# Batched Gram lower-triangle kernel: the transposing and packing of each group of batches moved into the matmul loop of the next group, with doubled product and output buffers and a separate path for the last group

A Trainium2 kernel in raw Bass, reviewed for correctness before it was run.

## The reference

~~~python
import numpy as np
import jax
import jax.numpy as jnp
def _softmax(x, axis=-1):
    return jax.nn.softmax(x, axis=axis)
def _gelu(x):
    return jax.nn.gelu(x, approximate=True)
def _silu(x):
    return jax.nn.silu(x)
def _sigmoid(x):
    return jax.nn.sigmoid(x)
def _layernorm(x, axis=-1, eps=1e-05):
    m = jnp.mean(x, axis=axis, keepdims=True)
    v = jnp.var(x, axis=axis, keepdims=True)
    return (x - m) / jnp.sqrt(v + eps)
def _scatter_add(tgt, idx, src, axis=0):
    return tgt.at[idx].add(src)
def _segment_sum(src, seg, n):
    return jax.ops.segment_sum(src, seg, n)
kernel_name = 'mk_rec_standalone_d1_rec_r8_078547'
def setup_inputs(seed: int=0):
    np.random.seed(seed)
    _w = jnp.asarray
    def _rec_inputs():
        import jax
        import jax.numpy as jnp
        _rk = jax.random.key(seed)
        r_inputs = -4.11716e-05 + 1 * jax.random.normal(jax.random.fold_in(_rk, 1), (2048, 64, 256), jnp.float32)
        return r_inputs
    r_inputs = _rec_inputs()
    def _L0_rec_setup():
        import jax, jax.numpy as jnp
        import numpy as np
        B, N, D = (1024, 64, 256)
        key = jax.random.key(seed)
        inputs = jax.random.normal(key, (B, N, D), dtype=jnp.float32)
        return {'inputs': inputs}
    _L0_rec_all = _L0_rec_setup()
    _L0_rec_in = {k: v for k, v in _L0_rec_all.items() if k in ()}
    del _L0_rec_all
    return {'r_inputs': r_inputs}
def reference(r_inputs):
    import jax
    import jax.numpy as jnp
    def _L0_rec_ref(inputs):
        import jax, jax.numpy as jnp
        import numpy as np
        B, N, D = (1024, 64, 256)
        Z = jnp.einsum('bnd,bmd->bnm', inputs, inputs)
        n = inputs.shape[1]
        li, lj = jnp.tril_indices(n, k=-1)
        return Z[:, li, lj]
    y = _L0_rec_ref(r_inputs)
    return y
_drawn_inputs = setup_inputs
def setup_inputs(seed=0):
    import zlib
    import numpy as np
    out = dict(_drawn_inputs(seed))
    spreads = {}
    factors = {}
    for name, (base, spread) in spreads.items():
        noise = np.random.default_rng([zlib.crc32(name.encode()), seed]).standard_normal(out[name].shape)
        drawn = base * np.exp(spread * noise) if base else spread * noise
        out[name] = jnp.asarray(drawn.astype(out[name].dtype))
    for name, factor in factors.items():
        out[name] = (out[name] * factor).astype(out[name].dtype)
    return out
~~~

## The kernel before

This version passed the check below.

~~~python
from contextlib import ExitStack
import concourse.bass as bass
from concourse import mybir
F32 = mybir.dt.float32
NOT_EQUAL = mybir.AluOpType.not_equal
PARTS = 128
HALF = PARTS // 2
BLOCK = 32
QUADRANTS = PARTS // BLOCK
SIDES = 2
def first_column(i):
    return i * (i - 1) // 2
def gram_lower_triangle(nc: bass.Bass, x: bass.AP, y: bass.AP):
    BATCHES, ROWS, DIM = x.shape
    PACKED = y.shape[1]
    JOINED = ROWS // BLOCK
    CHUNKS = DIM // BLOCK
    SLOTS = 2
    TILE = QUADRANTS * SIDES * SLOTS
    PER_SIDE = QUADRANTS * SLOTS
    GROUP = SIDES * PARTS
    TILES = GROUP // TILE
    GROUPS = BATCHES // GROUP
    IN_RING = 8
    TURNED_RING = 2
    SETS = 2
    BANKS = 4
    BANK_ROWS = 4
    PART_ROWS = BANKS * BANK_ROWS
    PARTS_OF_TRIANGLE = ROWS // PART_ROWS
    ARRAY_TILES = QUADRANTS * SIDES
    AHEAD = TURNED_RING
    GIVEN_BY_TILES = TILES // SETS
    GIVEN_A_GROUP = GIVEN_BY_TILES + 2 * (PARTS_OF_TRIANGLE // SETS)
    x_pairs = x.rearrange("b (i r) d -> (b i) (r d)", r=JOINED)
    with ExitStack() as stack:
        def sbuf(name, shape):
            return stack.enter_context(nc.sbuf_tensor(name, shape, F32))
        def semaphore(name):
            return stack.enter_context(nc.semaphore(name))
        x_in = sbuf("x_in", [PARTS, IN_RING, SIDES * SLOTS, JOINED * DIM])
        x_turned = sbuf("x_turned", [PARTS, TURNED_RING, SIDES * SLOTS, CHUNKS, ROWS])
        products = sbuf("products", [PARTS, ROWS, PARTS])
        packed_rows = sbuf("packed_rows", [PARTS, SIDES, PACKED])
        identity = sbuf("identity", [PARTS, PARTS])
        bank_sets = [stack.enter_context(nc.psum_tensor(f"bank_set{s}", [PARTS, BANKS, 2 * BANK_ROWS, ROWS], F32))
                     for s in range(SETS)]
        loaded = [semaphore(f"loaded{k}") for k in range(IN_RING)]
        turned = semaphore("turned")
        multiplied = semaphore("multiplied")
        given_back = [semaphore(f"set_given_back{s}") for s in range(SETS)]
        unpaired = semaphore("unpaired")
        stored = semaphore("stored")
        zeroed = semaphore("zeroed")
        identity_ready = semaphore("identity_ready")
        block = stack.enter_context(nc.Block())
        def rows_of(part, packer):
            first = part * PART_ROWS + packer * (PART_ROWS // 2)
            return range(max(1, first), first + PART_ROWS // 2)
        def pack(engine, copy, packer, group, part):
            engine.wait_ge(unpaired, group * PARTS_OF_TRIANGLE + (part + 1))
            for i in rows_of(part, packer):
                at = i % PART_ROWS
                row = bank_sets[part % SETS][:, at // BANK_ROWS].rearrange("p (r s) j -> p r s j", s=SIDES)
                last = copy(packed_rows[:, :, first_column(i):first_column(i) + i],
                            row[:, at % BANK_ROWS, :, 0:i])
            last.then_inc(given_back[part % SETS], 1)
        @block.sync
        def _(sync):
            with sync.Fori(0, BATCHES // (TILE * IN_RING)) as lap:
                for k in range(IN_RING):
                    sync.wait_ge(turned, lap * IN_RING + (k + 1))
                    first = (lap * IN_RING + k) * (TILE * BLOCK)
                    sync.dma_start(x_in[:, k], x_pairs[bass.ds(first, TILE * BLOCK)].rearrange(
                        "(k p) e -> p k e", p=PARTS)).then_inc(loaded[k], 16)
        @block.gpsimd
        def _(pool):
            pool.sem_inc(turned, IN_RING)
            pool.sem_inc(multiplied, TURNED_RING * ARRAY_TILES)
            pool.sem_inc(given_back[0], 1)
            pool.sem_inc(given_back[1], 1)
            pool.sem_inc(stored, 1)
            nc.gpsimd.memset(identity[:], 0.0).then_inc(zeroed, 1)
            pool.wait_ge(zeroed, 1)
            nc.gpsimd.affine_select(
                out=identity[:], in_=identity[:], compare_op=NOT_EQUAL, fill=1.0, base=0, pattern=[[-1, PARTS]],
                channel_multiplier=1).then_inc(identity_ready, 1)
        @block.vector
        def _(dve):
            def turn(group, t):
                k = t % IN_RING
                laps = TILES // IN_RING
                dve.wait_ge(loaded[k], (group * laps + t // IN_RING + 1) * 16)
                dve.wait_ge(multiplied, (group * TILES + (t + 1)) * ARRAY_TILES)
                nc.vector.transpose(
                    x_turned[:, t % TURNED_RING].rearrange("p k c (i r) -> p k r c i", r=JOINED),
                    x_in[:, k].rearrange("p k (r c d) -> p k r c d", r=JOINED, c=CHUNKS)).then_inc(turned, 1)
            def pack_group(group):
                dve.wait_ge(stored, group * (SIDES * 16) + 1)
                for part in range(PARTS_OF_TRIANGLE):
                    pack(dve, nc.vector.tensor_copy, 1, group, part)
            for t in range(AHEAD):
                turn(0, t)
            with dve.Fori(0, GROUPS - 1) as group:
                for t in range(AHEAD, TILES + AHEAD):
                    turn(group, t)
                pack_group(group)
            for t in range(AHEAD, TILES):
                turn(GROUPS - 1, t)
            pack_group(GROUPS - 1)
        @block.tensor
        def _(pe):
            def multiply(group, q, s):
                pe.wait_ge(given_back[s], group * GIVEN_A_GROUP + q + 1)
                pe.wait_ge(turned, group * TILES + q * SETS + (IN_RING + s + 1))
                for slot in range(SLOTS):
                    for c in range(CHUNKS):
                        for g in range(QUADRANTS):
                            for side in range(SIDES):
                                rows = x_turned[g * BLOCK:(g + 1) * BLOCK, s, side * SLOTS + slot, c, :]
                                done = nc.tensor.matmul(
                                    bank_sets[s][side * HALF:(side + 1) * HALF, g, slot, :], rows, rows,
                                    start=c == 0, stop=c == CHUNKS - 1)
                                if slot == SLOTS - 1 and c == CHUNKS - 1:
                                    done.then_inc(multiplied, 1)
            def unpair(group, part):
                s = part % SETS
                if part == 0:
                    for other in range(SETS):
                        pe.wait_ge(given_back[other], group * GIVEN_A_GROUP + (GIVEN_BY_TILES + 1))
                elif part >= SETS:
                    pe.wait_ge(given_back[s], group * GIVEN_A_GROUP + (GIVEN_BY_TILES + 2 * (part // SETS) + 1))
                for i in range(max(1, part * PART_ROWS), (part + 1) * PART_ROWS):
                    at = i % PART_ROWS
                    last = nc.tensor.transpose(
                        bank_sets[s][:, at // BANK_ROWS].rearrange("p (r s) j -> p r (s j)", s=SIDES)[:, at % BANK_ROWS],
                        products[:, i, :], identity[:])
                last.then_inc(unpaired, 1)
            pe.wait_ge(identity_ready, 1)
            with pe.Fori(0, GROUPS) as group:
                with pe.Fori(0, TILES // SETS) as q:
                    for s in range(SETS):
                        multiply(group, q, s)
                for part in range(PARTS_OF_TRIANGLE):
                    unpair(group, part)
        @block.scalar
        def _(act):
            def keep(group, q, s):
                act.wait_ge(multiplied, (group * TILES + q * SETS + (TURNED_RING + s + 1)) * ARRAY_TILES)
                nc.scalar.copy(
                    products[:, :, bass.ds((q * SETS + s) * PER_SIDE, PER_SIDE)].rearrange(
                        "p i (b g) -> p i b g", g=QUADRANTS),
                    bank_sets[s][:, :, 0:SLOTS, :].rearrange("p g b i -> p i b g")).then_inc(given_back[s], 1)
            def store(group):
                for s in range(SETS):
                    act.wait_ge(given_back[s], group * GIVEN_A_GROUP + (GIVEN_A_GROUP + 1))
                rows = y[bass.ds(group * GROUP, GROUP)].rearrange("(t s u) c -> s t u c", s=SIDES, u=PER_SIDE)
                for side in range(SIDES):
                    act.dma_start(rows[side], packed_rows[:, side, :]).then_inc(stored, 16)
            with act.Fori(0, GROUPS) as group:
                with act.Fori(0, TILES // SETS) as q:
                    for s in range(SETS):
                        keep(group, q, s)
                act.wait_ge(stored, group * (SIDES * 16) + 1)
                for part in range(PARTS_OF_TRIANGLE):
                    pack(act, nc.scalar.copy, 0, group, part)
                store(group)
            act.wait_ge(stored, GROUPS * (SIDES * 16) + 1)
def kernel(r_inputs):
    import numpy as np
    from concourse import bacc
    from concourse.bass_utils import run_bass_kernel_spmd
    x = np.ascontiguousarray(r_inputs)
    batches, rows, _ = x.shape
    nc = bacc.Bacc("TRN2", target_bir_lowering=False, num_devices=1)
    x_dram = nc.dram_tensor("x_dram", x.shape, F32, kind="ExternalInput").ap()
    y_dram = nc.dram_tensor("y_dram", (batches, rows * (rows - 1) // 2), F32, kind="ExternalOutput").ap()
    gram_lower_triangle(nc, x_dram, y_dram)
    result = run_bass_kernel_spmd(nc, [{"x_dram": x}], core_ids=[0])
    return result.results[0]["y_dram"]
~~~

## The change

The earlier version finished all matmuls of a 256-batch group, then stopped to transpose and pack its triangle. This version spreads that work over the next group's eight tile pairs. In each pair GpSimd stages eight product rows in SBUF, TensorE transposes them into the unused slots of bank set 1, and ScalarE packs them beside its usual evacuation. Products and packed rows get two halves that alternate by group. The last group is unpaired in four parts, packed by ScalarE and VectorE together and stored in column slices.

~~~diff
--- before.py
+++ after.py
@@ -15,105 +15,123 @@
     PACKED = y.shape[1]
     JOINED = ROWS // BLOCK
     CHUNKS = DIM // BLOCK
     SLOTS = 2
-    TILE = QUADRANTS * SIDES * SLOTS
-    PER_SIDE = QUADRANTS * SLOTS
+    PER_QUADRANT = SIDES * SLOTS
+    TILE = QUADRANTS * PER_QUADRANT
+    TILES = BATCHES // TILE
+    PER_SIDE = TILE // SIDES
     GROUP = SIDES * PARTS
-    TILES = GROUP // TILE
     GROUPS = BATCHES // GROUP
+    GROUP_TILES = GROUP // TILE
     IN_RING = 8
-    TURNED_RING = 2
     SETS = 2
     BANKS = 4
-    BANK_ROWS = 4
-    PART_ROWS = BANKS * BANK_ROWS
-    PARTS_OF_TRIANGLE = ROWS // PART_ROWS
+    BANK_SLOTS = 8
     ARRAY_TILES = QUADRANTS * SIDES
-    AHEAD = TURNED_RING
-    GIVEN_BY_TILES = TILES // SETS
-    GIVEN_A_GROUP = GIVEN_BY_TILES + 2 * (PARTS_OF_TRIANGLE // SETS)
+    PAIRS = TILES // SETS
+    GROUP_PAIRS = GROUP_TILES // SETS
+    PAIR_ROWS = ROWS // GROUP_PAIRS
+    BANK_ROWS = PAIR_ROWS // BANKS
+    LAST_PARTS = 4
+    LAST_ROWS = ROWS // LAST_PARTS
+    LAST_BANK_ROWS = LAST_ROWS // BANKS
+    STEP = 2
     x_pairs = x.rearrange("b (i r) d -> (b i) (r d)", r=JOINED)
     with ExitStack() as stack:
         def sbuf(name, shape):
             return stack.enter_context(nc.sbuf_tensor(name, shape, F32))
         def semaphore(name):
             return stack.enter_context(nc.semaphore(name))
-        x_in = sbuf("x_in", [PARTS, IN_RING, SIDES * SLOTS, JOINED * DIM])
-        x_turned = sbuf("x_turned", [PARTS, TURNED_RING, SIDES * SLOTS, CHUNKS, ROWS])
-        products = sbuf("products", [PARTS, ROWS, PARTS])
-        packed_rows = sbuf("packed_rows", [PARTS, SIDES, PACKED])
+        x_in = sbuf("x_in", [PARTS, IN_RING, PER_QUADRANT, JOINED * DIM])
+        x_turned = sbuf("x_turned", [PARTS, SETS, PER_QUADRANT, CHUNKS, ROWS])
+        products = sbuf("products", [PARTS, 2 * ROWS, PARTS])
+        packed_rows = sbuf("packed_rows", [PARTS, 2, SIDES, PACKED])
+        staged_rows = sbuf("staged_rows", [PARTS, PAIR_ROWS, PARTS])
         identity = sbuf("identity", [PARTS, PARTS])
-        bank_sets = [stack.enter_context(nc.psum_tensor(f"bank_set{s}", [PARTS, BANKS, 2 * BANK_ROWS, ROWS], F32))
+        bank_sets = [stack.enter_context(nc.psum_tensor(f"bank_set{s}", [PARTS, BANKS, BANK_SLOTS, ROWS], F32))
                      for s in range(SETS)]
         loaded = [semaphore(f"loaded{k}") for k in range(IN_RING)]
-        turned = semaphore("turned")
-        multiplied = semaphore("multiplied")
+        turned = [semaphore(f"turned{s}") for s in range(SETS)]
         given_back = [semaphore(f"set_given_back{s}") for s in range(SETS)]
+        multiplied = [semaphore(f"multiplied{s}") for s in range(SETS)]
         unpaired = semaphore("unpaired")
-        stored = semaphore("stored")
+        last_unpaired = semaphore("last_unpaired")
+        last_packed = [semaphore("last_packed_by_scalar"), semaphore("last_packed_by_vector")]
+        stored = [semaphore(f"stored{b}") for b in range(2)]
         zeroed = semaphore("zeroed")
         identity_ready = semaphore("identity_ready")
         block = stack.enter_context(nc.Block())
-        def rows_of(part, packer):
-            first = part * PART_ROWS + packer * (PART_ROWS // 2)
-            return range(max(1, first), first + PART_ROWS // 2)
-        def pack(engine, copy, packer, group, part):
-            engine.wait_ge(unpaired, group * PARTS_OF_TRIANGLE + (part + 1))
-            for i in rows_of(part, packer):
-                at = i % PART_ROWS
-                row = bank_sets[part % SETS][:, at // BANK_ROWS].rearrange("p (r s) j -> p r s j", s=SIDES)
-                last = copy(packed_rows[:, :, first_column(i):first_column(i) + i],
-                            row[:, at % BANK_ROWS, :, 0:i])
-            last.then_inc(given_back[part % SETS], 1)
+        def pack_row(copy, group, i, bank, slot, s):
+            return copy(packed_rows[:, group % 2, :, first_column(i):first_column(i) + i],
+                        bank_sets[s][:, bank, slot:slot + SIDES, 0:i])
+        def pack_last(engine, copy, packer):
+            group = GROUPS - 1
+            banks = range(packer * (BANKS // 2), (packer + 1) * (BANKS // 2))
+            engine.wait_ge(stored[group % 2], group // 2 * (SIDES * 16))
+            for part in range(LAST_PARTS):
+                engine.wait_ge(last_unpaired, part + 1)
+                for bank in banks:
+                    for r in range(LAST_BANK_ROWS):
+                        i = part * LAST_ROWS + bank * LAST_BANK_ROWS + r
+                        if i > 0:
+                            last = pack_row(copy, group, i, bank, r * SIDES, part % SETS)
+                last.then_inc(last_packed[packer], 1)
         @block.sync
         def _(sync):
-            with sync.Fori(0, BATCHES // (TILE * IN_RING)) as lap:
-                for k in range(IN_RING):
-                    sync.wait_ge(turned, lap * IN_RING + (k + 1))
-                    first = (lap * IN_RING + k) * (TILE * BLOCK)
-                    sync.dma_start(x_in[:, k], x_pairs[bass.ds(first, TILE * BLOCK)].rearrange(
-                        "(k p) e -> p k e", p=PARTS)).then_inc(loaded[k], 16)
+            for t in range(TILES):
+                k = t % IN_RING
+                if t >= IN_RING:
+                    sync.wait_ge(turned[t % SETS], ((t - IN_RING) // SETS + 2) * STEP)
+                sync.dma_start(x_in[:, k], x_pairs[t * TILE * BLOCK:(t + 1) * TILE * BLOCK].rearrange(
+                    "(k p) e -> p k e", p=PARTS)).then_inc(loaded[k], 16)
+            group = GROUPS - 1
+            rows = y[group * GROUP:(group + 1) * GROUP].rearrange("(t s u) c -> s t u c", s=SIDES, u=PER_SIDE)
+            for part in range(LAST_PARTS):
+                for packer in range(2):
+                    sync.wait_ge(last_packed[packer], part + 1)
+                columns = slice(first_column(max(1, part * LAST_ROWS)), first_column((part + 1) * LAST_ROWS))
+                for side in range(SIDES):
+                    sync.dma_start(rows[side, :, :, columns], packed_rows[:, group % 2, side, columns]).then_inc(
+                        stored[group % 2], 16)
+            for b in range(2):
+                sync.wait_ge(stored[b], ((GROUPS - 1 - b) // 2 + (1 if b != group % 2 else LAST_PARTS)) * (SIDES * 16))
         @block.gpsimd
         def _(pool):
-            pool.sem_inc(turned, IN_RING)
-            pool.sem_inc(multiplied, TURNED_RING * ARRAY_TILES)
-            pool.sem_inc(given_back[0], 1)
-            pool.sem_inc(given_back[1], 1)
-            pool.sem_inc(stored, 1)
+            for s in range(SETS):
+                pool.sem_inc(turned[s], STEP)
+                pool.sem_inc(given_back[s], 2 * STEP)
             nc.gpsimd.memset(identity[:], 0.0).then_inc(zeroed, 1)
             pool.wait_ge(zeroed, 1)
             nc.gpsimd.affine_select(
                 out=identity[:], in_=identity[:], compare_op=NOT_EQUAL, fill=1.0, base=0, pattern=[[-1, PARTS]],
                 channel_multiplier=1).then_inc(identity_ready, 1)
+            for pair in range(GROUP_PAIRS, PAIRS):
+                group = pair // GROUP_PAIRS - 1
+                first_row = group % 2 * ROWS + pair % GROUP_PAIRS * PAIR_ROWS
+                if pair % GROUP_PAIRS == 0:
+                    for s in range(SETS):
+                        pool.wait_ge(given_back[s], (pair + 2) * STEP - s * (STEP // 2))
+                if pair > GROUP_PAIRS:
+                    pool.wait_ge(unpaired, pair - GROUP_PAIRS)
+                nc.gpsimd.tensor_copy(staged_rows[:], products[:, first_row:first_row + PAIR_ROWS, :]).then_inc(
+                    given_back[1], STEP // 2)
         @block.vector
         def _(dve):
-            def turn(group, t):
-                k = t % IN_RING
-                laps = TILES // IN_RING
-                dve.wait_ge(loaded[k], (group * laps + t // IN_RING + 1) * 16)
-                dve.wait_ge(multiplied, (group * TILES + (t + 1)) * ARRAY_TILES)
+            for t in range(TILES):
+                k, s, pair = t % IN_RING, t % SETS, t // SETS
+                dve.wait_ge(loaded[k], (t // IN_RING + 1) * 16)
+                if pair > 0:
+                    dve.wait_ge(multiplied[s], pair * ARRAY_TILES)
                 nc.vector.transpose(
-                    x_turned[:, t % TURNED_RING].rearrange("p k c (i r) -> p k r c i", r=JOINED),
-                    x_in[:, k].rearrange("p k (r c d) -> p k r c d", r=JOINED, c=CHUNKS)).then_inc(turned, 1)
-            def pack_group(group):
-                dve.wait_ge(stored, group * (SIDES * 16) + 1)
-                for part in range(PARTS_OF_TRIANGLE):
-                    pack(dve, nc.vector.tensor_copy, 1, group, part)
-            for t in range(AHEAD):
-                turn(0, t)
-            with dve.Fori(0, GROUPS - 1) as group:
-                for t in range(AHEAD, TILES + AHEAD):
-                    turn(group, t)
-                pack_group(group)
-            for t in range(AHEAD, TILES):
-                turn(GROUPS - 1, t)
-            pack_group(GROUPS - 1)
+                    x_turned[:, s].rearrange("p k c (i r) -> p k r c i", r=JOINED),
+                    x_in[:, k].rearrange("p k (r c d) -> p k r c d", r=JOINED, c=CHUNKS)).then_inc(turned[s], STEP)
+            pack_last(dve, nc.vector.tensor_copy, 1)
         @block.tensor
         def _(pe):
-            def multiply(group, q, s):
-                pe.wait_ge(given_back[s], group * GIVEN_A_GROUP + q + 1)
-                pe.wait_ge(turned, group * TILES + q * SETS + (IN_RING + s + 1))
+            def multiply(step, s):
+                pe.wait_ge(given_back[s], step)
+                pe.wait_ge(turned[s], step)
                 for slot in range(SLOTS):
                     for c in range(CHUNKS):
                         for g in range(QUADRANTS):
                             for side in range(SIDES):
@@ -121,52 +139,75 @@
                                 done = nc.tensor.matmul(
                                     bank_sets[s][side * HALF:(side + 1) * HALF, g, slot, :], rows, rows,
                                     start=c == 0, stop=c == CHUNKS - 1)
                                 if slot == SLOTS - 1 and c == CHUNKS - 1:
-                                    done.then_inc(multiplied, 1)
-            def unpair(group, part):
+                                    done.then_inc(multiplied[s], 1)
+            def unpair(out, row):
+                return nc.tensor.transpose(out.rearrange("p s j -> p (s j)"), row, identity[:])
+            first = 2 * STEP
+            last_of_first_group = first + GROUP_PAIRS * STEP
+            with pe.Fori(first, last_of_first_group, STEP) as step:
+                for s in range(SETS):
+                    multiply(step, s)
+            pe.wait_ge(identity_ready, 1)
+            with pe.Fori(last_of_first_group, first + PAIRS * STEP, STEP) as step:
+                for s in range(SETS):
+                    multiply(step, s)
+                for w in range(PAIR_ROWS):
+                    slot = SLOTS + w % BANK_ROWS * SIDES
+                    last = unpair(bank_sets[1][:, w // BANK_ROWS, slot:slot + SIDES], staged_rows[:, w])
+                last.then_inc(unpaired, 1)
+            group = GROUPS - 1
+            for part in range(LAST_PARTS):
                 s = part % SETS
                 if part == 0:
                     for other in range(SETS):
-                        pe.wait_ge(given_back[other], group * GIVEN_A_GROUP + (GIVEN_BY_TILES + 1))
+                        pe.wait_ge(given_back[other], first + PAIRS * STEP - other * (STEP // 2))
                 elif part >= SETS:
-                    pe.wait_ge(given_back[s], group * GIVEN_A_GROUP + (GIVEN_BY_TILES + 2 * (part // SETS) + 1))
-                for i in range(max(1, part * PART_ROWS), (part + 1) * PART_ROWS):
-                    at = i % PART_ROWS
-                    last = nc.tensor.transpose(
-                        bank_sets[s][:, at // BANK_ROWS].rearrange("p (r s) j -> p r (s j)", s=SIDES)[:, at % BANK_ROWS],
-                        products[:, i, :], identity[:])
-                last.then_inc(unpaired, 1)
-            pe.wait_ge(identity_ready, 1)
-            with pe.Fori(0, GROUPS) as group:
-                with pe.Fori(0, TILES // SETS) as q:
-                    for s in range(SETS):
-                        multiply(group, q, s)
-                for part in range(PARTS_OF_TRIANGLE):
-                    unpair(group, part)
+                    for packed in last_packed:
+                        pe.wait_ge(packed, part - SETS + 1)
+                for w in range(LAST_ROWS):
+                    if part * LAST_ROWS + w > 0:
+                        slot = w % LAST_BANK_ROWS * SIDES
+                        last = unpair(bank_sets[s][:, w // LAST_BANK_ROWS, slot:slot + SIDES],
+                                      products[:, group % 2 * ROWS + part * LAST_ROWS + w])
+                last.then_inc(last_unpaired, 1)
         @block.scalar
         def _(act):
-            def keep(group, q, s):
-                act.wait_ge(multiplied, (group * TILES + q * SETS + (TURNED_RING + s + 1)) * ARRAY_TILES)
-                nc.scalar.copy(
-                    products[:, :, bass.ds((q * SETS + s) * PER_SIDE, PER_SIDE)].rearrange(
+            def keep(pair, s):
+                group, in_group = pair // GROUP_PAIRS, pair % GROUP_PAIRS * SETS + s
+                act.wait_ge(multiplied[s], (pair + 1) * ARRAY_TILES)
+                return nc.scalar.copy(
+                    products[:, group % 2 * ROWS:(group % 2 + 1) * ROWS,
+                             in_group * PER_SIDE:(in_group + 1) * PER_SIDE].rearrange(
                         "p i (b g) -> p i b g", g=QUADRANTS),
-                    bank_sets[s][:, :, 0:SLOTS, :].rearrange("p g b i -> p i b g")).then_inc(given_back[s], 1)
+                    bank_sets[s][:, :, 0:SLOTS, :].rearrange("p g b i -> p i b g"))
             def store(group):
-                for s in range(SETS):
-                    act.wait_ge(given_back[s], group * GIVEN_A_GROUP + (GIVEN_A_GROUP + 1))
-                rows = y[bass.ds(group * GROUP, GROUP)].rearrange("(t s u) c -> s t u c", s=SIDES, u=PER_SIDE)
+                rows = y[group * GROUP:(group + 1) * GROUP].rearrange("(t s u) c -> s t u c", s=SIDES, u=PER_SIDE)
                 for side in range(SIDES):
-                    act.dma_start(rows[side], packed_rows[:, side, :]).then_inc(stored, 16)
-            with act.Fori(0, GROUPS) as group:
-                with act.Fori(0, TILES // SETS) as q:
-                    for s in range(SETS):
-                        keep(group, q, s)
-                act.wait_ge(stored, group * (SIDES * 16) + 1)
-                for part in range(PARTS_OF_TRIANGLE):
-                    pack(act, nc.scalar.copy, 0, group, part)
-                store(group)
-            act.wait_ge(stored, GROUPS * (SIDES * 16) + 1)
+                    act.dma_start(rows[side], packed_rows[:, group % 2, side]).then_inc(stored[group % 2], 16)
+            for pair in range(PAIRS):
+                keep(pair, 0).then_inc(given_back[0], STEP)
+                group = pair // GROUP_PAIRS - 1
+                first_row = pair % GROUP_PAIRS * PAIR_ROWS
+                if group < 0:
+                    keep(pair, 1).then_inc(given_back[1], STEP if pair < GROUP_PAIRS - 1 else STEP // 2)
+                    continue
+                if first_row == 0 and group > 0:
+                    act.wait_ge(given_back[0], (pair + 3) * STEP)
+                    store(group - 1)
+                if first_row == 0 and group >= 2:
+                    act.wait_ge(stored[group % 2], group // 2 * (SIDES * 16))
+                act.wait_ge(unpaired, pair - GROUP_PAIRS + 1)
+                keep(pair, 1)
+                for w in range(PAIR_ROWS):
+                    if first_row + w > 0:
+                        last = pack_row(nc.scalar.copy, group, first_row + w, w // BANK_ROWS,
+                                        SLOTS + w % BANK_ROWS * SIDES, 1)
+                last.then_inc(given_back[1], STEP // 2)
+            act.wait_ge(given_back[1], (PAIRS + 2) * STEP - STEP // 2)
+            store(GROUPS - 2)
+            pack_last(act, nc.scalar.copy, 0)
 def kernel(r_inputs):
     import numpy as np
     from concourse import bacc
     from concourse.bass_utils import run_bass_kernel_spmd
~~~

## The check

The check is the build for the chip, then a run in the instruction-level simulator with its race detector on. The run must end, and the outputs must be finite and agree with the reference within bounds. The ways it can end:

A. it passes
B. a data race: two accesses to the same memory (SBUF, PSUM or DRAM) that nothing orders, a PSUM bank conflict among them
C. a semaphore race: a wait that different increments can meet, or an increment or clear that is not ordered with a wait and can change what the wait sees
D. deadlock or hang: instructions wait on each other for ever, whether the build finds the cycle, the simulator stops, or the run times out
E. NaN or inf turns up in an output or on the way
F. wrong values: finite, but they differ from the reference by more than the check allows
G. a read of memory that was never written or still holds another tile's data, or an access out of bounds
H. the build refuses the kernel: no space, an operand or instruction that the hardware rules do not allow, or a check of the builder such as low-precision accumulation
I. the chip stops the program with an error

## The review, before the run

Numbers used: TILES=128, PAIRS=64, GROUP_PAIRS=8, GROUPS=8, PAIR_ROWS=8, BANK_ROWS=2, ARRAY_TILES=8, STEP=2.

**`given_back[1]`, with two incrementers.**
- It starts at 4. Pairs 0..6 add 2 and pair 7 adds 1, giving 19.
- GpSimd's wait at pair 8 is `(pair + 2) * STEP - s * (STEP // 2)` = 19. Its copy makes 20, which is `step` for pair 8.
- Afterwards each step needs one increment from ScalarE's last pack and one from GpSimd's next copy. Pair 9 needs 22 = 20 + 1 + 1.
- Neither engine can run ahead. GpSimd's next copy waits on `unpaired`, ScalarE's next pack too, and TensorE signals that only after passing its own wait.
- At pair 16 GpSimd wants 35 = 19 + 8 + 8. The final total is 19 + 56 + 56 = 131, which both ScalarE and TensorE wait for.

**`given_back[0]`.** It is 4 + 2 per pair. GpSimd's 20 at pair 8, ScalarE's `(pair + 3) * STEP` after its own `keep(pair, 0)`, and the final 132 all match.

**`turned[s]`.**
- The pool's initial +2 is no longer ordered before VectorE's first +2.
- TensorE's first wait is 4, so it needs both. VectorE's second increment on that set needs `multiplied[s]` >= 8, hence that wait.
- Sync's `((t - IN_RING) // SETS + 2) * STEP` is 4 at t=8 and 6 at t=10, exactly the transpose that freed the slot.

**`products` halves.** GpSimd reads the half of group G-1 during group G. ScalarE rewrites it at the first pair of G+1. The last copy reaches ScalarE through `given_back[1]`, TensorE and `unpaired`, so the overwrite is ordered.

**`staged_rows`.** One buffer. GpSimd waits for `unpaired >= pair - GROUP_PAIRS` before overwriting. TensorE reads after `multiply(step, 1)` has waited for the copy.

**PSUM.**
- Set 1 holds matmul results in slots 0..1 and transposes in slots 2..5. From pair 8 on, ScalarE's loop touches that set only after `unpaired`, so there it never reads beside a TensorE write.
- The transposes follow completed accumulation groups. The PSUM page says `first_mm` clears written-bits, not data, so slots 0..1 survive.
- The next `multiply` on the set waits for the last pack.
- In the tail, ScalarE reads banks 0..1 and VectorE banks 2..3. TensorE reuses a set only after both `last_packed` counts.

**`packed_rows` and stores.**
- Reuse waits are 32, 64 and 96, matching two 16-count DMAs per stored group.
- `pack_last` waits for `stored[1]` >= 96, from groups 1, 3 and 5, on both engines. Sync adds to that semaphore only after both have packed, so its increments cannot meet that wait.
- Final waits are 128 for buffer 0 and (3+4)*32 = 224 for buffer 1; both equal the increments.
- Partial stores read columns 0..120, 120..496, 496..1128 and 1128..2016 while later parts write other columns.

**Same-engine order.** `keep(pair, 1)` in later groups signals only through the last pack. The older `pack` also let its last copy signal for the earlier ones.

**Indices and space.**
- Transposes and packs agree on bank `w // BANK_ROWS` and slot `SLOTS + w % BANK_ROWS * SIDES`. The tail uses up to slot 7 of 8.
- Row 0 is never packed. All 2016 columns and 128 product columns are written.
- SBUF is 180 KiB per partition; the SBUF page puts usable space near 208 KiB. PSUM is exactly full at 16 KiB.
- Arithmetic is unchanged apart from an fp32 copy.

**Hang.** Pair 8 proceeds from ScalarE's pair 7, to GpSimd, to TensorE, to ScalarE. No cycle appears there, at group boundaries or in the tail.

**Least trust.** `then_inc(turned[s], STEP)` increments by 2 from a compute instruction; the skill overview speaks of compute semaphores stepping by 1. The earlier code already used `sem_inc` with larger amounts, which makes a refusal unlikely. Next is the unwaited step from row-tiled matmuls to full-array transposes in the same banks, which relies on TensorE's program order.

A 0.82, B 0.05, C 0.04, D 0.02, E 0.01, F 0.01, G 0.01, H 0.03, I 0.01
Forecast: A

## The result

The version passed the check. It also gave the right result on a Trainium2 chip.

## Why

No earlier try and no run with a part left out is shown. The explanation is the counts in the code, with a passing simulator run under the race detector and a right chip result. Every slip below is not run.

**`given_back[1]` fed by two engines.** The pool starts it at 4. ScalarE adds 2 for pairs 0 to 6 and 1 for pair 7, through `STEP if pair < GROUP_PAIRS - 1 else STEP // 2`, which gives 19. GpSimd's first copy makes 20, the `step` of pair 8.

From there each TensorE step needs one increment from ScalarE's last pack and one from GpSimd's next copy. Both engines first wait on `unpaired`, so neither can supply the other's share.
- If pair 7 added a full `STEP`, ScalarE alone would reach 20. TensorE could then read `staged_rows` before GpSimd's first copy.
- Without `pool.wait_ge(unpaired, pair - GROUP_PAIRS)`, the copies for pairs 9 and 10 could raise the count to 22. TensorE could start pair 9 on set 1 with ScalarE's pack of pair 8 still pending.

**`staged_rows`, one buffer.** The same `unpaired` wait keeps GpSimd from overwriting rows that TensorE still reads. The transposes follow `multiply(step, 1)`, whose `given_back` wait includes the copy.

**Set 1 in PSUM.** Matmul results use slots 0 and 1, and transposes use slots 2 to 5. From pair 8 on, ScalarE's loop reads both kinds only after `act.wait_ge(unpaired, pair - GROUP_PAIRS + 1)`. From then on, TensorE returns to the set for the next pair only after `last.then_inc(given_back[1], STEP // 2)`, which the last pack carries. If `keep(pair, 1)` gave the set back instead, the next matmuls could land while rows were still being packed.

**Two halves of `products`.** GpSimd starts a group at 20 and 19 at pair 8, and at 36 and 35 at pair 16. These are the totals after the previous group's last `keep` on each set; from pair 16 on, set 1's total also needs the packs that follow that `keep`. ScalarE rewrites a half one group later, after `unpaired` has shown that TensorE used the last staged rows. With one half, ScalarE would overwrite rows that GpSimd had not yet staged.

**`packed_rows` and the stores.** For a buffer that was stored before, ScalarE waits for `group // 2 * (SIDES * 16)`, which is 32, 64 or 96. Before `store(group - 1)` it waits for `(pair + 3) * STEP` on `given_back[0]`. That count is reached by its own `keep(pair, 0)`, which it issues after the packs. In `pack_last`, both packers wait for 96 on `stored[1]`, and sync adds to it only after both have packed a part.

**The last group.** TensorE starts at 132 on set 0 and 131 on set 1, the full totals. ScalarE packs banks 0 and 1 while VectorE packs banks 2 and 3. TensorE takes a set again only after both `last_packed` counts. Waiting for one packer would expose the other's banks.

**Input side.** The initial `turned[s]` increment of 2 cannot be replaced by VectorE's second one. That second increment needs `multiplied[s]` at 8, and TensorE's first multiply needs `turned[s]` at 4.

Several ScalarE copies carry no increment, and a later one on the same engine signals for them. The runs show that this was accepted here. They do not show how much margin it has, or which of the waits are stronger than needed.

## On a chip

A simulator pass leaves open whether real engine timing respects the orders that no semaphore states, such as the unsignalled `keep(pair, 1)` finishing before the last pack that signals for it. The reported chip run gave the right result, which supports this version but does not measure the margin. This rests on the code and that reported run; no other chip measurement of this kernel is shown.

## The review in hindsight

The review was right, and the count of `given_back[1]` decided it: "Neither engine can run ahead. GpSimd's next copy waits on `unpaired`, ScalarE's next pack too". Adding up 19, 20, 22, 35 and 131 showed that each wait needs every earlier increment. On this semaphore that closes early starts and counts that are never reached; cycles with the other waits needed the separate walk under Hang.

Its place of least trust, an increment of 2 from a compute instruction, was left as a doubt. The pass settles it for this kernel.

One step was thin. ScalarE's `(pair + 3) * STEP` wait was listed as matching, without saying what it protects. It makes the store wait until a copy issued after the packs has completed. The conclusion does not change.

## What to carry to other kernels

When two engines increment one semaphore, add up its value over every trip and show that each wait needs all earlier increments. Then check that neither engine can take a next turn that supplies the other's share before the waiter has moved on. When work moves into the next group's loop, list each buffer that now lives longer and find the wait that guards its next write. Check the first trip, the group boundary and the tail with real numbers, since the increments or the waits change there.
